# A change to a kernel

A Trainium2 kernel in raw Bass. Each change is traced through the code before it is run; then its result is given, and at the end why.

## The inputs

The reference program's inputs, by name, type and shape:

~~~text
L0_attn_x: float32 [16, 256, 128]
L0_attn_W_in: float32 [128, 512]
L0_attn_conv_w: float32 [4, 1, 256]
L0_attn_conv_b: float32 [256]
L0_attn_W_x: float32 [256, 96]
L0_attn_W_dt: float32 [64, 256]
L0_attn_b_dt: float32 [256]
L0_attn_A_log: float32 [256, 16]
L0_attn_D: float32 [256]
L0_attn_W_out: float32 [256, 128]
L0_ffn_gate_w: float32 [128, 64]
L0_ffn_gate_b: float32 [64]
L0_ffn_w1: float32 [64, 128, 512]
L0_ffn_b1: float32 [64, 512]
L0_ffn_w2: float32 [64, 512, 128]
L0_ffn_b2: float32 [64, 128]
~~~

## The kernel

This version passes the check below. Parts that the changes do not touch are left out, as marked.

~~~python
import concourse.bass as bass
from concourse import mybir
from contextlib import ExitStack
FP = mybir.dt.float32
BF = mybir.dt.bfloat16
I32 = mybir.dt.int32
U32 = mybir.dt.uint32
ALU = mybir.AluOpType
ACT = mybir.ActivationFunctionType
P = 128
T = 4096
D = 128
NI = T // P
E = 64
CAP = 64
H = 512
HC = H // P
K = 3
PAIRS = E // 2
RING = 8
ROUNDS = PAIRS // RING
BS, SEQ = 16, 256
C2 = 2
NS = 16
DTR = 64
KC = 4
CH = 512
NQ = T // CH
EPS = 1e-5
class Sems:
    def __init__(self, ctx, nc, prefix):
        self._c, self._nc, self._p, self._d = ctx, nc, prefix, {}
    def again(self, use, totals):
        return Use(self, use, totals)
    def __call__(self, name):
        if name not in self._d:
            self._d[name] = self._c.enter_context(self._nc.semaphore(f"{self._p}_{name}"))
        return self._d[name]
class Use:
    def __init__(self, sems, use, totals):
        self._s, self._u, self._t = sems, use, totals
    def __call__(self, name):
        return self._s(name)
    def at(self, name, value):
        return self._s(name), self._u * self._t[name] + value
LN_TOTALS = dict(stats=NI, meanvar=NI, rstd=13, normed=24, normed_act=8, transposed=8, xT=8)
MOE_TOTALS = dict(logits=4, L=4, m8=NI, ix8=NI, ixf=1, mdiff=1, gexp=1, gs=3, V=K, marks=2, mask=2, before=1, offset=1,
                  prefix=1, picked=7, WH=K, WL=1, WL_pool=K - 1, place=K, slotcode=1, decode=10, xn_stored=16,
                  zeroed=16 * K, x_psum=PAIRS, xt=PAIRS, h_psum=PAIRS, hs=PAIRS, ht_psum=PAIRS, hb=PAIRS,
                  hT=PAIRS, y_psum=PAIRS, yo=PAIRS, gdiag=K * NI, sum=8, x=8)
def macaron(nc, x_in, W_in, conv_w, conv_b, W_x, W_dt, b_dt, A_log, D_w, W_out,
            gate_w, gate_b, w1, b1, w2, b2, out):
    ctx = ExitStack()
    with ctx:
        def sb(name, shape, dt=FP):
            return ctx.enter_context(nc.sbuf_tensor(name, shape, dt))
        xn_dram = [nc.dram_tensor(f"xn_dram{f}", [T, D], FP).ap() for f in range(2)]
        y_dram = [nc.dram_tensor(f"y_dram{f}", [K * T, D], FP).ap() for f in range(2)]
        X = sb("X", [P, NI, D])
        R1 = sb("R1", [P, 4096])
        R2 = sb("R2", [P, 4096])
        BIG = sb("BIG", [P, 32768])
        ident = sb("ident", [P, P])
        zeros = sb("zeros", [P, 512])
        gw = sb("gw", [P, E])
        gb = sb("gb", [P, E])
# ... lines 67 to 87 left out
        earlier = sb("earlier", [P, P], BF)
        diag_m = sb("diag_m", [P, P], BF)
        ones = sb("ones", [P, E], BF)
        ixb = sb("ixb", [P, K, NI], BF)
        ci = sb("ci", [P, PAIRS], I32)
        rf = sb("rf", [P, 5, PAIRS])
        tok_idx = sb("tok_idx", [P, PAIRS], I32)
        row_idx = sb("row_idx", [P, PAIRS], I32)
        small = stack[:, :].bitcast(FP)
        rows = small[0:E, 0:H]
        m8 = small[:, 640:896].rearrange("p (i k) -> p i k", k=8)
        ix8 = small[:, 896:1152].bitcast(U32).rearrange("p (i k) -> p i k", k=8)
        XN = R1[:, :].rearrange("p (i d) -> p i d", d=D)
        XT = R2[:, :]
# ... lines 102 to 104 left out
        B0 = 2048 * RING
        L = BIG[:, B0:B0 + 2048].rearrange("p (i e) -> p i e", e=E)
        V = R2[:, 0:3072].bitcast(BF).rearrange("p (k e i) -> p k e i", k=K, i=NI)
        mask = R2[:, 3072:4096].bitcast(BF).rearrange("p (e i) -> p e i", i=NI)
        marks = BIG[:, B0:B0 + 1024].bitcast(BF).rearrange("p (e i) -> p e i", i=NI)
        prefix = BIG[:, B0 + 1024:B0 + 2048].bitcast(BF).rearrange("p (e i) -> p e i", i=NI)
        W = BIG[:, B0 + 2048:B0 + 8192].bitcast(BF)\
            .rearrange("p (k w e i) -> p k w e i", k=K, w=2, i=NI)
        B1 = B0 + 8192
        picked = BIG[:, B1:B1 + 3072].bitcast(BF).rearrange("p (k e i) -> p k e i", k=K, i=NI)
# ... lines 115 to 117 left out
              for u in range(2)]
        xt = [BIG[:, B1 + 3072 + 128 * u:B1 + 3200 + 128 * u] for u in range(2)]
        yo = [BIG[:, B1 + 3328 + 128 * s:B1 + 3456 + 128 * s] for s in range(RING)]
        b2s = [BIG[:, B1 + 4352 + 128 * s:B1 + 4480 + 128 * s] for s in range(RING)]
        B2 = B1 + 4352 + 128 * RING
        iotaE = BIG[:, B2:B2 + 1024].bitcast(BF).rearrange("p (e i) -> p e i", i=NI)
        place = [BIG[:, c:c + 1024].bitcast(BF).rearrange("p (n i) -> p n i", i=NI)
                 for c in (B0, B0 + 1024, B2 + 1024)]
        assert B2 + 2048 <= 32768
        xg = [R1[:, 128 * s:128 * s + 128] for s in range(RING)]
        gdiag = [R2[:, :], BIG[:, B0:B0 + 4096], BIG[:, B0 + 4096:B0 + 8192]]
        YK = BIG[:, 0:K * 4096].rearrange("p (k i d) -> p k i d", k=K, d=D)
        DT, DTU, HH, SG = [BIG[:, 8192 * m:8192 * m + 8192].rearrange("p (h t) -> p h t", h=C2)
# ... lines 131 to 139 left out
        AHEAD = 4
        CRED = 2
        ps = ctx.enter_context(nc.psum_tensor("ps", [P, 8, 512], FP))
        dBu = [ps[:, 0:2, :].rearrange("p h t -> p (h t)"), dBu_sb, dBu_more[:, 0, :], dBu_more[:, 1, :]]
        G = Sems(ctx, nc, "g")
        M = Sems(ctx, nc, "m")
        moe_sems, ln_sems = Sems(ctx, nc, "e"), Sems(ctx, nc, "l")
        F = [moe_sems.again(n, MOE_TOTALS) for n in range(2)]
        LNS = [ln_sems.again(n, LN_TOTALS) for n in range(3)]
        w1v = w1.rearrange("(a j) d h -> j d a h", a=2)
        w2v = w2.rearrange("(a j) (p c) d -> j p a (c d)", a=2, c=HC)
        def ln_vector(e, S, before_stats=None):
            for g in range(9):
                for i in range(4 * g, 4 * g + 4) if g < 8 else ():
                    if before_stats:
                        before_stats(i)
                    nc.vector.bn_stats(st[:, i, :], X[:, i, :]).then_inc(S("stats"), 1)
                for i in range(4 * g - 4, 4 * g) if g else ():
                    e.wait_ge(*S.at("stats", i + 1))
                    nc.vector.bn_aggr(mv[:, i, :], st[:, i, :]).then_inc(S("meanvar"), 1)
            n = 0
            def step(instruction):
                nonlocal n
                n += 1
                instruction.then_inc(S("rstd"), 1)
                e.wait_ge(*S.at("rstd", n))
            v, y, z = rs[:, 0, :], rs[:, 1, :], rs[:, 2, :]
            e.wait_ge(*S.at("meanvar", NI))
            step(nc.vector.tensor_scalar(v, mv[:, :, 1], EPS, None, ALU.add))
            step(nc.vector.tensor_single_scalar(z.bitcast(I32), v.bitcast(I32), 1, ALU.arith_shift_right))
            step(nc.vector.tensor_scalar(rstd[:, :].bitcast(I32), z.bitcast(I32), -1.0, float(0x5F3759DF),
                                         ALU.mult, ALU.add))
            for k in range(3):
                step(nc.vector.tensor_tensor(y, rstd[:, :], rstd[:, :], ALU.mult))
                step(nc.vector.scalar_tensor_tensor(out=z, in0=y, scalar=-0.5, in1=v, op0=ALU.mult, op1=ALU.mult))
                step(nc.vector.scalar_tensor_tensor(out=rstd[:, :], in0=z, scalar=1.5, in1=rstd[:, :],
                                                    op0=ALU.add, op1=ALU.mult))
            step(nc.vector.scalar_tensor_tensor(out=nmr[:, :], in0=mv[:, :, 0], scalar=-1.0, in1=rstd[:, :],
                                                op0=ALU.mult, op1=ALU.mult))
            for i in range(NI):
                if i % 4 < 3:
                    nc.vector.tensor_scalar(XN[:, i, :], X[:, i, :], mv[:, i, 0:1], rstd[:, i:i + 1],
                                            ALU.subtract, ALU.mult).then_inc(S("normed"), 1)
        def ln_scalar(e, S):
            e.wait_ge(*S.at("rstd", LN_TOTALS["rstd"]))
            for i in range(3, NI, 4):
                nc.scalar.activation(XN[:, i, :], X[:, i, :], ACT.Identity, bias=nmr[:, i:i + 1],
                                     scale=rstd[:, i:i + 1]).then_inc(S("normed_act"), 1)
        def ln_transpose(e, S, g):
            e.wait_ge(*S.at("normed", 3 * g + 3))
            e.wait_ge(*S.at("normed_act", g + 1))
            if g >= 2:
                e.wait_ge(*S.at("xT", g - 1))
            for k in range(4):
                last = nc.tensor.transpose(ps[:, g % 2, k * P:(k + 1) * P], XN[:, 4 * g + k, :], ident[:, :])
            last.then_inc(S("transposed"), 1)
        def ln_copy(e, S, g, in_time_order):
            e.wait_ge(*S.at("transposed", g + 1))
            src = ps[:, g % 2, :].rearrange("d (k p) -> d k p", k=4)
            if in_time_order:
                dst = XT.rearrange("d (p i) -> d i p", i=NI)[:, 4 * g:4 * g + 4, :]
            else:
                dst = XT.rearrange("d (i p) -> d i p", i=NI)[:, 4 * g:4 * g + 4, :]
            nc.scalar.activation(dst, src, ACT.Copy).then_inc(S("xT"), 1)
        def moe_sync(e, S, f):
            def load_w1(r, s):
                j = RING * r + s
                e.dma_start(w1s[s], w1v[bass.ds(j, 1)].rearrange("o d a h -> (o d) a h")).then_inc(G(f"w1_{s}"), 16)
            def load_w2(r, s):
                j = RING * r + s
                e.dma_start(BIG[:, 2048 * s + 1024:2048 * s + 2048].rearrange("p (a h) -> p a h", a=2),
                            w2v[bass.ds(j, 1)].rearrange("o p a h -> (o p) a h")).then_inc(G(f"w2_{s}"), 16)
                for a in range(2):
                    e.dma_start(b2s[s][a * CAP:(a + 1) * CAP, :],
                                b2[bass.ds(j + PAIRS * a, 1), :].broadcast_to([CAP, D])).then_inc(G(f"b2_{s}"), 16)
            for s in range(RING):
                load_w1(0, s)
                load_w2(0, s)
            if f == 0:
                e.wait_ge(*S.at("xn_stored", 16))
                for k in range(K):
                    e.dma_start(y_dram[0][k * T:(k + 1) * T, :].rearrange("(p a i) d -> p a (i d)", p=P, a=8),
                                zeros[:, :].unsqueeze(1).broadcast_to([P, 8, 512])).then_inc(S("zeroed"), 16)
            with e.Fori(1, ROUNDS) as r:
                for s in range(RING):
                    e.wait_ge(*S.at("h_psum", RING * r + s - RING + 1))
                    load_w1(r, s)
                    e.wait_ge(*S.at("y_psum", RING * r + s - RING + 1))
                    e.wait_ge(*S.at("yo", RING * r + s - RING + 1))
                    load_w2(r, s)
            e.wait_ge(*S.at("y_psum", PAIRS))
            for s in range(RING):
                e.wait_ge(G(f"scattered{s}"), 16 * ROUNDS * (f + 1))
            yv = y_dram[f].rearrange("(k p i) d -> k p i d", k=K, p=P)
            for q in range(4):
# ... lines 235 to 237 left out
        def moe_scalar(e, S, LS, f):
# ... lines 239 to 241 left out
            if f == 0:
                e.wait_ge(G("code"), 5)
            for k in range(K):
                e.wait_ge(*S.at("V", k + 1))
# ... lines 246 to 248 left out
            def xt_copy(j, s, r):
                e.wait_ge(*S.at("x_psum", j + 1))
                if not (type(j) is int and j < 2):
                    e.wait_ge(*S.at("h_psum", j - 1))
                nc.scalar.activation(xt[s % 2], ps[:, 7 * (s % 2), 0:P], ACT.Copy).then_inc(S("xt"), 1)
            def gelu(j, s, r):
                e.wait_ge(*S.at("hb", j + 1))
                if not (type(j) is int and j < 2):
                    e.wait_ge(*S.at("y_psum", j - 1))
                nc.scalar.activation(hT[s % 2].rearrange("p c n -> p (c n)"), hb[s % 2], ACT.Gelu)\
                    .then_inc(S("hT"), 1)
            def gate_diagonals(j, s, r):
                for k in range(K):
                    nc.scalar.activation(gdiag[k][:, bass.ds(P * j, P)], ident[:, :], ACT.Copy,
                                         scale=gate[:, bass.ds(j, 1), k]).then_inc(S("gdiag"), 1)
            for j in range(3):
                xt_copy(j, j, 0)
            e.wait_ge(*S.at("gs", 3))
            gelu(0, 0, 0)
            pipeline(e, RING, ROUNDS, [(3, xt_copy), (1, gelu), (0, gate_diagonals)])
        def pipeline(e, ring, rounds, stages):
            def one(r):
                for s in range(ring):
                    for lead, do in stages:
                        j, slot, rr = ring * r + s + lead, (s + lead) % ring, r
                        if s + lead < 0:
                            rr = r - 1
                        elif s + lead >= ring:
                            rr = r + 1
                        if type(r) is int and not 0 <= j < ring * rounds:
                            continue
                        do(j, slot, rr)
            one(0)
            with e.Fori(1, rounds - 1) as r:
                one(r)
            one(rounds - 1)
        def moe_tensor(e, S, LS, f):
            def logits(g):
                e.wait_ge(*LS.at("xT", 2 * g + 2))
                if g >= 2:
                    e.wait_ge(*S.at("L", g - 1))
                for k in range(8):
                    i = 8 * g + k
                    last = nc.tensor.matmul(ps[:, 2 + g % 2, E * k:E * k + E], XT[:, i * P:i * P + P], gw[:, :],
                                            start=True, stop=True)
                last.then_inc(S("logits"), 1)
            for g in range(8):
                ln_transpose(e, LS, g)
                if g >= 3 and g % 2 == 1:
                    logits((g - 3) // 2)
            logits(3)
            e.wait_ge(*S.at("marks", 2))
            if f == 0:
                e.wait_ge(G("code"), 5)
            for i in range(NI):
                nc.tensor.matmul(ps[:, 2, 0:E], earlier[:, :], marks[:, :, i], start=(i == 0), stop=False)
            nc.tensor.matmul(ps[:, 2, 0:E], diag_m[:, :], ones[:, :], start=False, stop=True).then_inc(S("before"), 1)
            e.wait_ge(*S.at("WL", 1))
            for k in range(K):
                e.wait_ge(*S.at("WH", k + 1))
                if k:
                    e.wait_ge(*S.at("WL_pool", k))
                e.wait_ge(*S.at("place", k + 1))
                for i in range(NI):
                    for a in range(2):
                        last = nc.tensor.matmul(ps[a * CAP:(a + 1) * CAP, 3, 0:2 * PAIRS], place[k][:, :, i],
                                                W[:, k, :, a * PAIRS:(a + 1) * PAIRS, i],
                                                start=(k == 0 and i == 0), stop=(k == K - 1 and i == NI - 1))
            last.then_inc(S("slotcode"), 1)
            def later(j):
                return not (type(j) is int and j < 2)
            def t_in(j, s, r):
                e.wait_ge(G(f"gathered{s}"), 16 * (ROUNDS * f + r + 1))
                if later(j):
                    e.wait_ge(*S.at("xt", j - 1))
                nc.tensor.transpose(ps[:, 7 * (s % 2), 0:P], xg[s], ident[:, :]).then_inc(S("x_psum"), 1)
            def mm1(j, s, r):
                e.wait_ge(*S.at("xt", j + 1))
                e.wait_ge(G(f"w1_{s}"), 16 * (ROUNDS * f + r + 1))
                if later(j):
                    e.wait_ge(*S.at("hs", j - 1))
                for a in range(2):
                    last = nc.tensor.matmul(ps[a * CAP:(a + 1) * CAP, 1 + s % 2, :], xt[s % 2][:, a * CAP:(a + 1) * CAP],
                                            w1s[s][:, a, :], start=True, stop=True)
                last.then_inc(S("h_psum"), 1)
            def ht(j, s, r):
                e.wait_ge(*S.at("hs", j + 1))
                if later(j):
                    e.wait_ge(*S.at("hb", j - 1))
                for c in range(HC):
                    last = nc.tensor.transpose(ps[:, 3 + s % 2, c * P:(c + 1) * P],
                                               hs[s % 2].rearrange("n (p c) -> n c p", c=HC)[:, c, :], ident[:, :])
                last.then_inc(S("ht_psum"), 1)
            def mm2(j, s, r):
                e.wait_ge(*S.at("hT", j + 1))
                e.wait_ge(G(f"w2_{s}"), 16 * (ROUNDS * f + r + 1))
                if later(j):
                    e.wait_ge(*S.at("yo", j - 1))
                for c in range(HC):
                    for a in range(2):
                        last = nc.tensor.matmul(ps[a * CAP:(a + 1) * CAP, 5 + s % 2, 0:D],
                                                hT[s % 2][:, c, a * CAP:(a + 1) * CAP], w2s[s][:, a, c, :],
                                                start=(c == 0), stop=(c == HC - 1))
                last.then_inc(S("y_psum"), 1)
            t_in(0, 0, 0)
            t_in(1, 1, 0)
# ... lines 355 to 359 left out
            e.wait_ge(*S.at("gdiag", K * NI))
            e.wait_ge(*S.at("yo", PAIRS))
            for g in range(8):
                if g % 2 == 0:
# ... lines 364 to 369 left out
                last.then_inc(S("sum"), 1)
        def moe_vector(e, S, LS, f, before_stats=None):
            ln_vector(e, LS, before_stats)
            for g in range(4):
                e.wait_ge(*S.at("logits", g + 1))
                nc.vector.tensor_tensor(L[:, 8 * g:8 * g + 8, :],
                                        ps[:, 2 + g % 2, :].rearrange("p (i e) -> p i e", e=E),
                                        gb[:, :].unsqueeze(1).broadcast_to([P, 8, E]), ALU.add).then_inc(S("L"), 1)
            for g in range(4):
                e.wait_ge(*S.at("L", g + 1))
                for i in range(8 * g, 8 * g + 8):
                    nc.vector.max(m8[:, i, :], L[:, i, :]).then_inc(S("m8"), 1)
            for i in range(NI):
                e.wait_ge(*S.at("m8", i + 1))
                nc.vector.max_index(ix8[:, i, :], m8[:, i, :], L[:, i, :]).then_inc(S("ix8"), 1)
            e.wait_ge(*S.at("ix8", NI))
            nc.vector.tensor_copy(ixb[:, :, :].rearrange("p k i -> p i k"), ix8[:, :, 0:K]).then_inc(S("ixf"), 1)
            nc.vector.tensor_tensor(gate[:, :, :], m8[:, :, 0:K], m8[:, :, 0:1].broadcast_to([P, NI, K]),
                                    ALU.subtract).then_inc(S("mdiff"), 1)
            e.wait_ge(*S.at("ixf", 1))
            e.wait_ge(G("code"), 5 + f)
            for k in range(K):
                nc.vector.tensor_tensor(V[:, k], iotaE, ixb[:, k, :].unsqueeze(1).broadcast_to([P, E, NI]),
# ... lines 393 to 419 left out
            for k in range(K):
                nc.vector.tensor_tensor(place[k], iotaE, picked[:, k, 0:1, :].broadcast_to([P, CAP, NI]),
                                        ALU.is_equal).then_inc(S("place"), 1)
            e.wait_ge(*S.at("gexp", 1))
            nc.vector.reduce_sum(gsum[:, :], gate[:, :, :], axis=mybir.AxisListType.X).then_inc(S("gs"), 1)
# ... lines 425 to 431 left out
            def dec(instruction):
                nonlocal n
                n += 1
                instruction.then_inc(S("decode"), 1)
                e.wait_ge(*S.at("decode", n))
            high_part, low_part = ps[:, 3, 0:PAIRS], ps[:, 3, PAIRS:2 * PAIRS]
            k32, base, tok, row, empty = [rf[:, m, :] for m in range(5)]
            e.wait_ge(*S.at("slotcode", 1))
            dec(nc.vector.tensor_copy(ci[:, :], low_part))
            dec(nc.vector.tensor_single_scalar(ci[:, :], ci[:, :], 32 * K, ALU.bitwise_and))
            dec(nc.vector.tensor_copy(k32, ci[:, :]))
# ... lines 443 to 446 left out
            nc.vector.tensor_scalar(empty, high_part, 0.0, float(2 * K * T), ALU.is_equal, ALU.mult)\
                .then_inc(S("decode"), 1)
            nc.vector.scalar_tensor_tensor(out=row, in0=k32, scalar=float(T // 32), in1=tok,
                                           op0=ALU.mult, op1=ALU.add).then_inc(S("decode"), 1)
            e.wait_ge(*S.at("decode", 9))
            nc.vector.tensor_tensor(row_idx[:, :], row, empty, ALU.add).then_inc(S("decode"), 1)
            def later(j):
                return not (type(j) is int and j < 2)
            def h_copy(j, s, r):
                e.wait_ge(*S.at("h_psum", j + 1))
                if later(j):
                    e.wait_ge(*S.at("ht_psum", j - 1))
                nc.vector.tensor_copy(hs[s % 2], ps[:, 1 + s % 2, :]).then_inc(S("hs"), 1)
            def bias1(j, s, r):
                e.wait_ge(*S.at("ht_psum", j + 1))
                if later(j):
                    e.wait_ge(*S.at("hT", j - 1))
                bias = b1T[:, bass.ds(2 * HC * j, 2 * HC)].unsqueeze(2).broadcast_to([P, 2 * HC, CAP])
                nc.vector.tensor_tensor(hb[s % 2].rearrange("p (c n) -> p c n", n=CAP),
                                        ps[:, 3 + s % 2, :].rearrange("p (c n) -> p c n", n=CAP), bias,
                                        ALU.add).then_inc(S("hb"), 1)
            def y_bias(j, s, r):
                e.wait_ge(*S.at("y_psum", j + 1))
                e.wait_ge(G(f"b2_{s}"), 32 * (ROUNDS * f + r + 1))
                if f or not (type(r) is int and r == 0):
                    e.wait_ge(G(f"scattered{s}"), 16 * (ROUNDS * f + r))
                nc.vector.tensor_tensor(yo[s], ps[:, 5 + s % 2, 0:D], b2s[s], ALU.add).then_inc(S("yo"), 1)
            h_copy(0, 0, 0)
            h_copy(1, 1, 0)
            bias1(0, 0, 0)
            pipeline(e, RING, ROUNDS, [(2, h_copy), (1, bias1), (0, y_bias)])
        def moe_residual(e, S, g):
            e.wait_ge(*S.at("sum", g + 1))
            t = X[:, 4 * g:4 * g + 4, :].rearrange("p i d -> p (i d)")
            nc.vector.tensor_tensor(t, t, ps[:, g, :], ALU.add).then_inc(S("x"), 1)
        def moe_residual_ahead(e, S, i):
            if i % 4 == 0:
                if i == 0:
                    moe_residual(e, S, 0)
                if i + 4 < NI:
                    moe_residual(e, S, i // 4 + 1)
                e.wait_ge(*S.at("x", i // 4 + 1))
        def moe_pool(e, S, LS, f):
            e.wait_ge(*LS.at("normed", 24))
            e.wait_ge(*LS.at("normed_act", 8))
            e.dma_start(xn_dram[f].rearrange("(p i) d -> p (i d)", p=P), R1[:, :]).then_inc(S("xn_stored"), 16)
            e.wait_ge(*S.at("logits", 4))
            nc.gpsimd.memset(mask, 1.0).then_inc(S("mask"), 1)
# ... lines 495 to 502 left out
            def gather(j):
                s = j % RING
                if j >= RING:
                    e.wait_ge(*S.at("x_psum", j - RING + 1))
                nc.gpsimd.indirect_dma_start(
                    xg[s], None, xn_dram[f], bass.IndirectOffsetOnAxis(tok_idx[:, j:j + 1].bitcast(U32), 0),
                    bounds_check=T - 1, oob_is_err=False).then_inc(G(f"gathered{s}"), 16)
# ... lines 510 to 524 left out
        def mamba_tensor(e):
            LS = LNS[1]
# ... lines 527 to 530 left out
            def raw(q, u, r):
                e.wait_ge(M("conv"), q - 2 + CRED + 1)
                for m in range(2):
                    last = nc.tensor.matmul(ps[:, 2 * u + m, :], Win[:, m * P:(m + 1) * P],
                                            XT[:, bass.ds(CH * q, CH)], start=True, stop=True)
                last.then_inc(M("raw_psum"), 1)
            def gates(q, u, r):
                e.wait_ge(M("sg"), q - 2 + CRED + 1)
                for m in range(2):
                    last = nc.tensor.matmul(ps[:, 4 + 2 * u + m, :], Win[:, (2 + m) * P:(3 + m) * P],
                                            XT[:, bass.ds(CH * q, CH)], start=True, stop=True)
                last.then_inc(M("gate_psum"), 1)
# ... lines 543 to 545 left out
            def x_proj(q, u, r):
                e.wait_ge(M("ts"), q - 2 + CRED + 1)
                e.wait_ge(M("rest"), q - 2 + CRED + 1)
                for h in range(C2):
                    last = nc.tensor.matmul(ps[0:DTR + 2 * NS, u, :], Wx[:, h, :], HH[:, h, bass.ds(CH * q, CH)],
                                            start=(h == 0), stop=(h == C2 - 1))
                last.then_inc(M("x_psum"), 1)
            def dt_proj(q, u, r):
                e.wait_ge(M("ts"), q + 1 + CRED)
                e.wait_ge(M("z"), q - 2 + CRED + 1)
                for h in range(C2):
                    last = nc.tensor.matmul(ps[:, 2 + 2 * u + h, :], Wdt[:, h * P:(h + 1) * P], ts[:, u, :],
                                            start=True, stop=True)
                last.then_inc(M("dt_psum"), 1)
            x_proj(0, 0, 0)
            pipeline(e, 2, NQ // 2, [(1, x_proj), (0, dt_proj)])
            e.wait_ge(M("z"), NQ + CRED)
            e.wait_ge(M("stack"), NQ + CRED)
            e.wait_ge(M("diagD"), C2)
            def spread_b(q, n):
                step = NS * q + n
                e.wait_ge(M("dbu"), step + CRED)
                nc.tensor.matmul(ps[:, 2, :], sel[0:96, n:n + 1].broadcast_to([96, P]), stack[0:96, bass.ds(CH * q, CH)],
                                 start=True, stop=True).then_inc(M("b_psum"), 1)
            def spread_c(q, n):
                step = NS * q + n
                e.wait_ge(M("cs"), step + CRED)
                nc.tensor.matmul(ps[:, 3, :], sel[0:96, NS + n:NS + n + 1].broadcast_to([96, P]), stack[0:96, bass.ds(CH * q, CH)],
                                 start=True, stop=True).then_inc(M("c_psum"), 1)
            def chunk(q, u, last_chunk):
                e.wait_ge(M("y"), q - 2 + CRED + 1)
# ... lines 577 to 609 left out
        def mamba_scalar(e):
            LS = LNS[1]
            def own_wait():
                e.sem_inc(M("held"), 1)
# ... lines 614 to 616 left out
            def last_tap(q, u, r):
                e.wait_ge(M("raw_psum"), q + 1)
                e.wait_ge(M("h"), q - 2 + CRED + 1)
                for h in range(C2):
                    last = nc.scalar.activation(cv[:, u, h, :], ps[:, 2 * u + h, :], ACT.Identity,
                                                bias=vcol[:, h, 4:5], scale=vcol[:, h, 3:4])
                last.then_inc(M("last_tap"), 1)
            def gate_silu(q, u, r):
                e.wait_ge(M("gate_psum"), q + 1)
                own_wait()
                nc.scalar.activation(SG[:, :, bass.ds(CH * q, CH)], ps[:, 4 + 2 * u:6 + 2 * u, :], ACT.Silu)\
                    .then_inc(M("sg"), 1)
            def h_silu(q, u, r):
                e.wait_ge(M("conv"), q + 1 + CRED)
                own_wait()
                nc.scalar.activation(HH[:, :, bass.ds(CH * q, CH)], cv[:, u, :, :], ACT.Silu).then_inc(M("h"), 1)
# ... lines 633 to 635 left out
            def x_parts(q, u, r):
                e.wait_ge(M("x_psum"), q + 1)
                e.wait_ge(M("dt_psum"), q - 2 + CRED + 1)
                nc.scalar.activation(ts[:, u, :], ps[0:DTR, u, :], ACT.Copy).then_inc(M("ts"), 1)
                nc.scalar.activation(stack[0:32, bass.ds(CH * q, CH)], ps[DTR:DTR + 2 * NS, u, :], ACT.Copy)\
                    .then_inc(M("hi"), 1)
            def mid(q, u, r):
                e.wait_ge(M("rest"), q + 1 + CRED)
                own_wait()
                nc.scalar.activation(stack[32:64, bass.ds(CH * q, CH)], bcr[:, u, :], ACT.Copy).then_inc(M("mid"), 1)
            def exponential(q, u, r):
                e.wait_ge(M("minus_abs"), q + 1)
                own_wait()
                t = DTU[:, :, bass.ds(CH * q, CH)]
                nc.scalar.activation(t, t, ACT.Exp).then_inc(M("exp"), 1)
            x_parts(0, 0, 0)
            mid(0, 0, 0)
            pipeline(e, 2, NQ // 2, [(1, x_parts), (0, exponential), (1, mid)])
            e.wait_ge(M("exp"), NQ)
            with e.Fori(0, NQ) as q:
                t = DTU[:, :, bass.ds(CH * q, CH)]
                nc.scalar.activation(t, t, ACT.Ln, bias=1.0).then_inc(M("ln"), 1)
            e.wait_ge(M("stack"), NQ + CRED)
            e.wait_ge(M("dA_zero"), 1)
            with e.Fori(0, NQ) as q:
# ... lines 661 to 692 left out
            def rest(q, u, r):
                e.wait_ge(M("hi"), q + 1)
                e.wait_ge(M("stack"), q - 2 + CRED + 1)
                nc.vector.tensor_tensor(bcr[:, u, :], ps[DTR:DTR + 2 * NS, u, :], stack[0:32, bass.ds(CH * q, CH)],
                                        ALU.subtract).then_inc(M("rest"), 1)
            def z(q, u, r):
                e.wait_ge(M("dt_psum"), q + 1 + CRED)
                for h in range(C2):
                    last = nc.vector.tensor_scalar(DT[:, h, bass.ds(CH * q, CH)], ps[:, 2 + 2 * u + h, :],
                                                   vcol[:, h, 5:6], None, ALU.add)
                last.then_inc(M("z"), 1)
            def minus_abs(q, u, r):
                e.wait_ge(M("z"), q + 1 + CRED)
                t = DT[:, :, bass.ds(CH * q, CH)]
                nc.vector.scalar_tensor_tensor(out=DTU[:, :, bass.ds(CH * q, CH)], in0=t, scalar=-1.0, in1=t,
                                               op0=ALU.mult, op1=ALU.min).then_inc(M("minus_abs"), 1)
# ... lines 709 to 711 left out
            def dt(q):
                e.wait_ge(M("ln"), q + 1)
                t = DT[:, :, bass.ds(CH * q, CH)]
                nc.vector.scalar_tensor_tensor(out=t, in0=t, scalar=0.0, in1=DTU[:, :, bass.ds(CH * q, CH)],
                                               op0=ALU.max, op1=ALU.add).then_inc(M("dt"), 1)
            def dtu(q):
                e.wait_ge(M("dt"), q + 1)
                nc.vector.tensor_tensor(DTU[:, :, bass.ds(CH * q, CH)], DT[:, :, bass.ds(CH * q, CH)],
                                        HH[:, :, bass.ds(CH * q, CH)], ALU.mult).then_inc(M("dtu"), 1)
            def y_out(q, u):
                e.wait_ge(M("summed"), NS * q + NS + CRED)
                t = SG[:, :, bass.ds(CH * q, CH)]
                nc.vector.tensor_tensor(t, ps[:, 4 + 2 * u:6 + 2 * u, :], t, ALU.mult).then_inc(M("y"), 1)
            def times_b(q, n):
                step = NS * q + n
                if n == 0:
                    e.wait_ge(M("dtu"), q + 1)
                e.wait_ge(M("b_psum"), step + 1)
                e.wait_ge(M("scanned"), step - AHEAD + AHEAD + 1)
                nc.vector.tensor_tensor(dBu[n % AHEAD].rearrange("p (h t) -> p h t", h=C2),
                                        DTU[:, :, bass.ds(CH * q, CH)],
                                        ps[:, 2, :].unsqueeze(1).broadcast_to([P, C2, CH]),
                                        ALU.mult).then_inc(M("dbu"), 1)
            def scan(q, n):
                step = NS * q + n
                e.wait_ge(M("prod"), step - 2 + CRED + 1)
                e.wait_ge(M("dbu"), step + CRED + 1)
                e.wait_ge(M("dA"), 2 * step + 2)
                nc.vector.tensor_tensor_scan(stt[:, n % 2].rearrange("p h t -> p (h t)"),
                                             dA[:, n % 2].rearrange("p h b t -> p (h b t)"), dBu[n % AHEAD],
                                             0.0, ALU.mult, ALU.add).then_inc(M("scanned"), 1)
# ... lines 743 to 766 left out
        def mamba_residual(e, i):
            def add(g):
                e.wait_ge(M("o_psum"), g + 1)
                t = X[:, 4 * g:4 * g + 4, :].rearrange("p i d -> p (i d)")
                nc.vector.tensor_tensor(t, t, ps[:, g % 2, :], ALU.add).then_inc(M("x"), 1)
            if i % 4 == 0:
                if i == 0:
                    add(0)
                if i + 4 < NI:
                    add(i // 4 + 1)
                e.wait_ge(M("x"), i // 4 + 1)
        def mamba_pool(e):
            def lo(q, u, r):
                e.wait_ge(M("mid"), q + 1)
                nc.gpsimd.tensor_tensor(stack[64:96, bass.ds(CH * q, CH)], bcr[:, u, :],
                                        stack[32:64, bass.ds(CH * q, CH)], ALU.subtract).then_inc(M("stack"), 1)
# ... lines 783 to 828 left out
        def _(e):
            def expert_numbers():
                nc.gpsimd.iota(iotaE, pattern=[[1, E], [0, NI]], base=0, channel_multiplier=0,
                               allow_small_or_imprecise_dtypes=True).then_inc(G("code"), 1)
            nc.gpsimd.memset(vrow[:, :], 0.0).then_inc(G("vrow0"), 1)
            nc.gpsimd.memset(ident[:, :], 0.0).then_inc(G("id0"), 1)
            nc.gpsimd.memset(zeros[:, :], 0.0).then_inc(G("zeros"), 1)
            e.wait_ge(G("id0"), 1)
            nc.gpsimd.affine_select(out=ident[:, :], in_=ident[:, :], compare_op=ALU.not_equal, fill=1.0, base=0,
                                    pattern=[[-1, P]], channel_multiplier=1).then_inc(G("ident"), 1)
            expert_numbers()
            nc.gpsimd.iota(low[:, :, :], pattern=[[32, K], [1, NI]], base=0, channel_multiplier=0,
                           allow_small_or_imprecise_dtypes=True).then_inc(G("code"), 1)
            nc.gpsimd.iota(high[:, :], pattern=[[0, 1]], base=1, channel_multiplier=1,
                           allow_small_or_imprecise_dtypes=True).then_inc(G("code"), 1)
            nc.gpsimd.memset(earlier[:, :], 1.0).then_inc(G("ones"), 1)
            nc.gpsimd.memset(diag_m[:, :], -1.0).then_inc(G("ones"), 1)
            nc.gpsimd.memset(ones[:, :], 1.0).then_inc(G("ones"), 1)
            e.wait_ge(G("ones"), 3)
            nc.gpsimd.affine_select(out=earlier[:, :], in_=earlier[:, :], compare_op=ALU.is_gt, fill=0.0, base=0,
                                    pattern=[[1, P]], channel_multiplier=-1).then_inc(G("code"), 1)
            nc.gpsimd.affine_select(out=diag_m[:, :], in_=diag_m[:, :], compare_op=ALU.is_equal, fill=0.0, base=0,
                                    pattern=[[-1, P]], channel_multiplier=1).then_inc(G("code"), 1)
            nc.gpsimd.memset(sel[:, :], 0.0).then_inc(G("sel0"), 1)
            for name in ("sg", "conv", "h", "ts", "rest", "z", "dt_psum", "stack", "prod", "summed", "dbu",
                         "cs", "y"):
# ... lines 855 to 894 left out
        def _(e):
            moe_vector(e, F[0], LNS[0], 0, lambda i: e.wait_ge(G(f"x{i // 8}"), 16) if i % 8 == 0 else None)
            mamba_vector(e)
            moe_vector(e, F[1], LNS[2], 1, lambda i: mamba_residual(e, i))
            for g in range(8):
                moe_residual(e, F[1], g)
# ... lines 901 to 918 left out
_INS = ['L0_attn_x', 'L0_attn_W_in', 'L0_attn_conv_w', 'L0_attn_conv_b', 'L0_attn_W_x', 'L0_attn_W_dt',
        'L0_attn_b_dt', 'L0_attn_A_log', 'L0_attn_D', 'L0_attn_W_out', 'L0_ffn_gate_w', 'L0_ffn_gate_b',
        'L0_ffn_w1', 'L0_ffn_b1', 'L0_ffn_w2', 'L0_ffn_b2']
_OUTS = [((BS, SEQ, D), 'float32')]
def kernel(**inputs):
# ... lines 924 to 928 left out
    for name in _INS:
        a = _np.ascontiguousarray(inputs[name])
        arrays[f"in_{name}"] = a
        args.append(nc.dram_tensor(f"in_{name}", a.shape, mybir.dt.from_np(a.dtype), kind="ExternalInput").ap())
    for i, (shape, dtype) in enumerate(_OUTS):
        dt = mybir.dt.from_np(_np.dtype(dtype))
        args.append(nc.dram_tensor(f"out_{i}", shape, dt, kind="ExternalOutput").ap())
# ... lines 936 to 939 left out
~~~

## The check

Each version is built for the chip and then run in the instruction-level simulator with its race detector on. The run must end, and the outputs must be finite and agree with the reference within bounds. A version can fail by a data race, a semaphore race, a deadlock, NaN or inf, wrong values, a read of memory that it has not written, or a refusal by the build. The simulator fills memory that was never written with NaN and refuses most reads of bytes that still belong to an earlier tile. The race detector takes semaphore waits and drains, with what follows from them, as order. Queue order serves between TensorE's matmuls and transposes, except in the row-tile case below; on another engine it does not order a compute instruction's write after an earlier compute instruction's read, whatever the distance. It also counts as data races, when nothing orders them, two engines on one PSUM bank and 32-partition quadrant, reads included; two matmuls from different row tiles of one tiling mode into one bank and quadrant; and two Pool instructions in which different Q7 cores both read or both write the same 16 partitions, the cores being counted from each operand's start partition. A wait on an engine's compute instruction covers its earlier compute instructions. Most reads of SBUF or PSUM bytes last written under another tensor's name are refused, padding included.

## Change 1, to the kernel above

~~~diff
--- before.py
+++ after.py
@@ -45,7 +45,7 @@
         return self._s(name), self._u * self._t[name] + value
 LN_TOTALS = dict(stats=NI, meanvar=NI, rstd=13, normed=24, normed_act=8, transposed=8, xT=8)
 MOE_TOTALS = dict(logits=4, L=4, m8=NI, ix8=NI, ixf=1, mdiff=1, gexp=1, gs=3, V=K, marks=2, mask=2, before=1, offset=1,
-                  prefix=1, picked=7, WH=K, WL=1, WL_pool=K - 1, place=K, slotcode=1, decode=10, xn_stored=16,
+                  prefix=1, picked=7, WH=K, WL=1, WL_pool=K - 1, place=K, code=1, code_sb=1, slotcode=1, decode=10, xn_stored=16,
                   zeroed=16 * K, x_psum=PAIRS, xt=PAIRS, h_psum=PAIRS, hs=PAIRS, ht_psum=PAIRS, hb=PAIRS,
                   hT=PAIRS, y_psum=PAIRS, yo=PAIRS, gdiag=K * NI, sum=8, x=8)
 def macaron(nc, x_in, W_in, conv_w, conv_b, W_x, W_dt, b_dt, A_log, D_w, W_out,
@@ -88,9 +88,12 @@
         earlier = sb("earlier", [P, P], BF)
         diag_m = sb("diag_m", [P, P], BF)
         ones = sb("ones", [P, E], BF)
+        one = sb("one", [1, CAP])
         ixb = sb("ixb", [P, K, NI], BF)
         ci = sb("ci", [P, PAIRS], I32)
         rf = sb("rf", [P, 5, PAIRS])
+        gtmp = sb("gtmp", [P, 1])
+        code_sb = sb("code_sb", [P, CAP])
         tok_idx = sb("tok_idx", [P, PAIRS], I32)
         row_idx = sb("row_idx", [P, PAIRS], I32)
         small = stack[:, :].bitcast(FP)
@@ -118,12 +121,13 @@
               for u in range(2)]
         xt = [BIG[:, B1 + 3072 + 128 * u:B1 + 3200 + 128 * u] for u in range(2)]
         yo = [BIG[:, B1 + 3328 + 128 * s:B1 + 3456 + 128 * s] for s in range(RING)]
-        b2s = [BIG[:, B1 + 4352 + 128 * s:B1 + 4480 + 128 * s] for s in range(RING)]
-        B2 = B1 + 4352 + 128 * RING
+        b2s = [BIG[0:1, B1 + 4352 + 256 * s:B1 + 4608 + 256 * s].rearrange("o (a d) -> o a d", a=2)
+               for s in range(RING)]
+        B2 = B1 + 4352 + 256 * RING
         iotaE = BIG[:, B2:B2 + 1024].bitcast(BF).rearrange("p (e i) -> p e i", i=NI)
         place = [BIG[:, c:c + 1024].bitcast(BF).rearrange("p (n i) -> p n i", i=NI)
-                 for c in (B0, B0 + 1024, B2 + 1024)]
-        assert B2 + 2048 <= 32768
+                 for c in (B0, B0 + 1024, B1 + 3072)]
+        assert B2 + 1024 <= 32768
         xg = [R1[:, 128 * s:128 * s + 128] for s in range(RING)]
         gdiag = [R2[:, :], BIG[:, B0:B0 + 4096], BIG[:, B0 + 4096:B0 + 8192]]
         YK = BIG[:, 0:K * 4096].rearrange("p (k i d) -> p k i d", k=K, d=D)
@@ -147,6 +151,7 @@
         F = [moe_sems.again(n, MOE_TOTALS) for n in range(2)]
         LNS = [ln_sems.again(n, LN_TOTALS) for n in range(3)]
         w1v = w1.rearrange("(a j) d h -> j d a h", a=2)
+        b2v = b2.rearrange("(a j) d -> j a d", a=2)
         w2v = w2.rearrange("(a j) (p c) d -> j p a (c d)", a=2, c=HC)
         def ln_vector(e, S, before_stats=None):
             for g in range(9):
@@ -188,14 +193,14 @@
         def ln_transpose(e, S, g):
             e.wait_ge(*S.at("normed", 3 * g + 3))
             e.wait_ge(*S.at("normed_act", g + 1))
-            if g >= 2:
-                e.wait_ge(*S.at("xT", g - 1))
+            if g >= 4:
+                e.wait_ge(*S.at("xT", g - 3))
             for k in range(4):
-                last = nc.tensor.transpose(ps[:, g % 2, k * P:(k + 1) * P], XN[:, 4 * g + k, :], ident[:, :])
+                last = nc.tensor.transpose(ps[:, 4 + g % 4, k * P:(k + 1) * P], XN[:, 4 * g + k, :], ident[:, :])
             last.then_inc(S("transposed"), 1)
         def ln_copy(e, S, g, in_time_order):
             e.wait_ge(*S.at("transposed", g + 1))
-            src = ps[:, g % 2, :].rearrange("d (k p) -> d k p", k=4)
+            src = ps[:, 4 + g % 4, :].rearrange("d (k p) -> d k p", k=4)
             if in_time_order:
                 dst = XT.rearrange("d (p i) -> d i p", i=NI)[:, 4 * g:4 * g + 4, :]
             else:
@@ -209,9 +214,13 @@
                 j = RING * r + s
                 e.dma_start(BIG[:, 2048 * s + 1024:2048 * s + 2048].rearrange("p (a h) -> p a h", a=2),
                             w2v[bass.ds(j, 1)].rearrange("o p a h -> (o p) a h")).then_inc(G(f"w2_{s}"), 16)
-                for a in range(2):
-                    e.dma_start(b2s[s][a * CAP:(a + 1) * CAP, :],
-                                b2[bass.ds(j + PAIRS * a, 1), :].broadcast_to([CAP, D])).then_inc(G(f"b2_{s}"), 16)
+                e.dma_start(b2s[s], b2v[bass.ds(j, 1)]).then_inc(G(f"b2_{s}"), 16)
+            def reload_w1(j, s, r):
+                e.wait_ge(*S.at("h_psum", j - RING + 1))
+                load_w1(r, s)
+            def reload_w2(j, s, r):
+                e.wait_ge(*S.at("y_psum", j - RING + 1))
+                load_w2(r, s)
             for s in range(RING):
                 load_w1(0, s)
                 load_w2(0, s)
@@ -220,13 +229,9 @@
                 for k in range(K):
                     e.dma_start(y_dram[0][k * T:(k + 1) * T, :].rearrange("(p a i) d -> p a (i d)", p=P, a=8),
                                 zeros[:, :].unsqueeze(1).broadcast_to([P, 8, 512])).then_inc(S("zeroed"), 16)
-            with e.Fori(1, ROUNDS) as r:
-                for s in range(RING):
-                    e.wait_ge(*S.at("h_psum", RING * r + s - RING + 1))
-                    load_w1(r, s)
-                    e.wait_ge(*S.at("y_psum", RING * r + s - RING + 1))
-                    e.wait_ge(*S.at("yo", RING * r + s - RING + 1))
-                    load_w2(r, s)
+            for s in range(2):
+                reload_w1(RING + s, s, 1)
+            pipeline(e, RING, ROUNDS, [(2, reload_w1), (0, reload_w2)], 1)
             e.wait_ge(*S.at("y_psum", PAIRS))
             for s in range(RING):
                 e.wait_ge(G(f"scattered{s}"), 16 * ROUNDS * (f + 1))
@@ -261,25 +266,22 @@
                 for k in range(K):
                     nc.scalar.activation(gdiag[k][:, bass.ds(P * j, P)], ident[:, :], ACT.Copy,
                                          scale=gate[:, bass.ds(j, 1), k]).then_inc(S("gdiag"), 1)
+            nc.scalar.activation(gtmp[:, :], ident[:, 0:1], ACT.Gelu)
             for j in range(3):
                 xt_copy(j, j, 0)
             e.wait_ge(*S.at("gs", 3))
             gelu(0, 0, 0)
             pipeline(e, RING, ROUNDS, [(3, xt_copy), (1, gelu), (0, gate_diagonals)])
-        def pipeline(e, ring, rounds, stages):
+        def pipeline(e, ring, rounds, stages, start=0):
             def one(r):
                 for s in range(ring):
                     for lead, do in stages:
-                        j, slot, rr = ring * r + s + lead, (s + lead) % ring, r
-                        if s + lead < 0:
-                            rr = r - 1
-                        elif s + lead >= ring:
-                            rr = r + 1
+                        j, slot, rr = ring * r + s + lead, (s + lead) % ring, r + (s + lead) // ring
                         if type(r) is int and not 0 <= j < ring * rounds:
                             continue
                         do(j, slot, rr)
-            one(0)
-            with e.Fori(1, rounds - 1) as r:
+            one(start)
+            with e.Fori(start + 1, rounds - 1) as r:
                 one(r)
             one(rounds - 1)
         def moe_tensor(e, S, LS, f):
@@ -292,6 +294,8 @@
                     last = nc.tensor.matmul(ps[:, 2 + g % 2, E * k:E * k + E], XT[:, i * P:i * P + P], gw[:, :],
                                             start=True, stop=True)
                 last.then_inc(S("logits"), 1)
+            if f == 0:
+                e.wait_ge(G("one"), 1)
             for g in range(8):
                 ln_transpose(e, LS, g)
                 if g >= 3 and g % 2 == 1:
@@ -310,10 +314,15 @@
                     e.wait_ge(*S.at("WL_pool", k))
                 e.wait_ge(*S.at("place", k + 1))
                 for i in range(NI):
-                    for a in range(2):
-                        last = nc.tensor.matmul(ps[a * CAP:(a + 1) * CAP, 3, 0:2 * PAIRS], place[k][:, :, i],
-                                                W[:, k, :, a * PAIRS:(a + 1) * PAIRS, i],
-                                                start=(k == 0 and i == 0), stop=(k == K - 1 and i == NI - 1))
+                    last = nc.tensor.matmul(ps[:, 3, 0:CAP], W[:, k].rearrange("p w e i -> p i (w e)")[:, i, :],
+                                            place[k][:, :, i], start=(k == 0 and i == 0),
+                                            stop=(k == K - 1 and i == NI - 1))
+            last.then_inc(S("code"), 1)
+            e.wait_ge(*S.at("code_sb", 1))
+            for a in range(2):
+                last = nc.tensor.matmul(ps[a * CAP:(a + 1) * CAP, 2, 0:2 * PAIRS], code_sb[:, :],
+                                        ident[:, :].rearrange("p (w a j) -> p a w j", w=2, a=2)[:, a],
+                                        start=True, stop=True)
             last.then_inc(S("slotcode"), 1)
             def later(j):
                 return not (type(j) is int and j < 2)
@@ -344,11 +353,15 @@
                 e.wait_ge(G(f"w2_{s}"), 16 * (ROUNDS * f + r + 1))
                 if later(j):
                     e.wait_ge(*S.at("yo", j - 1))
+                e.wait_ge(G(f"b2_{s}"), 16 * (ROUNDS * f + r + 1))
+                for a in range(2):
+                    nc.tensor.matmul(ps[a * CAP:(a + 1) * CAP, 5 + s % 2, 0:D], one[:, :], b2s[s][:, a, :],
+                                     start=True, stop=False)
                 for c in range(HC):
                     for a in range(2):
                         last = nc.tensor.matmul(ps[a * CAP:(a + 1) * CAP, 5 + s % 2, 0:D],
                                                 hT[s % 2][:, c, a * CAP:(a + 1) * CAP], w2s[s][:, a, c, :],
-                                                start=(c == 0), stop=(c == HC - 1))
+                                                start=False, stop=(c == HC - 1))
                 last.then_inc(S("y_psum"), 1)
             t_in(0, 0, 0)
             t_in(1, 1, 0)
@@ -370,18 +383,18 @@
                 last.then_inc(S("sum"), 1)
         def moe_vector(e, S, LS, f, before_stats=None):
             ln_vector(e, LS, before_stats)
-            for g in range(4):
-                e.wait_ge(*S.at("logits", g + 1))
-                nc.vector.tensor_tensor(L[:, 8 * g:8 * g + 8, :],
-                                        ps[:, 2 + g % 2, :].rearrange("p (i e) -> p i e", e=E),
-                                        gb[:, :].unsqueeze(1).broadcast_to([P, 8, E]), ALU.add).then_inc(S("L"), 1)
-            for g in range(4):
-                e.wait_ge(*S.at("L", g + 1))
-                for i in range(8 * g, 8 * g + 8):
+            for g in range(5):
+                if g < 4:
+                    e.wait_ge(*S.at("logits", g + 1))
+                    nc.vector.tensor_tensor(L[:, 8 * g:8 * g + 8, :],
+                                            ps[:, 2 + g % 2, :].rearrange("p (i e) -> p i e", e=E),
+                                            gb[:, :].unsqueeze(1).broadcast_to([P, 8, E]), ALU.add).then_inc(S("L"), 1)
+                for i in range(8 * g - 8, 8 * g) if g else ():
+                    e.wait_ge(*S.at("m8", i + 1))
+                    nc.vector.max_index(ix8[:, i, :], m8[:, i, :], L[:, i, :]).then_inc(S("ix8"), 1)
+                for i in range(8 * g, 8 * g + 8) if g < 4 else ():
+                    e.wait_ge(*S.at("L", g + 1))
                     nc.vector.max(m8[:, i, :], L[:, i, :]).then_inc(S("m8"), 1)
-            for i in range(NI):
-                e.wait_ge(*S.at("m8", i + 1))
-                nc.vector.max_index(ix8[:, i, :], m8[:, i, :], L[:, i, :]).then_inc(S("ix8"), 1)
             e.wait_ge(*S.at("ix8", NI))
             nc.vector.tensor_copy(ixb[:, :, :].rearrange("p k i -> p i k"), ix8[:, :, 0:K]).then_inc(S("ixf"), 1)
             nc.vector.tensor_tensor(gate[:, :, :], m8[:, :, 0:K], m8[:, :, 0:1].broadcast_to([P, NI, K]),
@@ -434,8 +447,10 @@
                 n += 1
                 instruction.then_inc(S("decode"), 1)
                 e.wait_ge(*S.at("decode", n))
-            high_part, low_part = ps[:, 3, 0:PAIRS], ps[:, 3, PAIRS:2 * PAIRS]
+            high_part, low_part = ps[:, 2, 0:PAIRS], ps[:, 2, PAIRS:2 * PAIRS]
             k32, base, tok, row, empty = [rf[:, m, :] for m in range(5)]
+            e.wait_ge(*S.at("code", 1))
+            nc.vector.tensor_copy(code_sb[:, :], ps[:, 3, 0:CAP]).then_inc(S("code_sb"), 1)
             e.wait_ge(*S.at("slotcode", 1))
             dec(nc.vector.tensor_copy(ci[:, :], low_part))
             dec(nc.vector.tensor_single_scalar(ci[:, :], ci[:, :], 32 * K, ALU.bitwise_and))
@@ -465,16 +480,15 @@
                 nc.vector.tensor_tensor(hb[s % 2].rearrange("p (c n) -> p c n", n=CAP),
                                         ps[:, 3 + s % 2, :].rearrange("p (c n) -> p c n", n=CAP), bias,
                                         ALU.add).then_inc(S("hb"), 1)
-            def y_bias(j, s, r):
+            def y_copy(j, s, r):
                 e.wait_ge(*S.at("y_psum", j + 1))
-                e.wait_ge(G(f"b2_{s}"), 32 * (ROUNDS * f + r + 1))
                 if f or not (type(r) is int and r == 0):
                     e.wait_ge(G(f"scattered{s}"), 16 * (ROUNDS * f + r))
-                nc.vector.tensor_tensor(yo[s], ps[:, 5 + s % 2, 0:D], b2s[s], ALU.add).then_inc(S("yo"), 1)
+                nc.vector.tensor_copy(yo[s], ps[:, 5 + s % 2, 0:D]).then_inc(S("yo"), 1)
             h_copy(0, 0, 0)
             h_copy(1, 1, 0)
             bias1(0, 0, 0)
-            pipeline(e, RING, ROUNDS, [(2, h_copy), (1, bias1), (0, y_bias)])
+            pipeline(e, RING, ROUNDS, [(2, h_copy), (1, bias1), (0, y_copy)])
         def moe_residual(e, S, g):
             e.wait_ge(*S.at("sum", g + 1))
             t = X[:, 4 * g:4 * g + 4, :].rearrange("p i d -> p (i d)")
@@ -558,7 +572,8 @@
                                             start=True, stop=True)
                 last.then_inc(M("dt_psum"), 1)
             x_proj(0, 0, 0)
-            pipeline(e, 2, NQ // 2, [(1, x_proj), (0, dt_proj)])
+            x_proj(1, 1, 0)
+            pipeline(e, 2, NQ // 2, [(2, x_proj), (0, dt_proj)])
             e.wait_ge(M("z"), NQ + CRED)
             e.wait_ge(M("stack"), NQ + CRED)
             e.wait_ge(M("diagD"), C2)
@@ -652,8 +667,8 @@
             mid(0, 0, 0)
             pipeline(e, 2, NQ // 2, [(1, x_parts), (0, exponential), (1, mid)])
             e.wait_ge(M("exp"), NQ)
-            with e.Fori(0, NQ) as q:
-                t = DTU[:, :, bass.ds(CH * q, CH)]
+            for q in range(NQ):
+                t = DTU[:, :, CH * q:CH * q + CH]
                 nc.scalar.activation(t, t, ACT.Ln, bias=1.0).then_inc(M("ln"), 1)
             e.wait_ge(M("stack"), NQ + CRED)
             e.wait_ge(M("dA_zero"), 1)
@@ -845,6 +860,8 @@
             nc.gpsimd.memset(diag_m[:, :], -1.0).then_inc(G("ones"), 1)
             nc.gpsimd.memset(ones[:, :], 1.0).then_inc(G("ones"), 1)
             e.wait_ge(G("ones"), 3)
+            nc.gpsimd.memset(one[:, :], 1.0).then_inc(G("one"), 1)
+            e.wait_ge(G("one"), 1)
             nc.gpsimd.affine_select(out=earlier[:, :], in_=earlier[:, :], compare_op=ALU.is_gt, fill=0.0, base=0,
                                     pattern=[[1, P]], channel_multiplier=-1).then_inc(G("code"), 1)
             nc.gpsimd.affine_select(out=diag_m[:, :], in_=diag_m[:, :], compare_op=ALU.is_equal, fill=0.0, base=0,
~~~

### Trace

1. Hunks in order.
- Totals: `code=1, code_sb=1`.
- SBUF: new `one` [1,64], `gtmp` [P,1] and `code_sb` [P,64], together 516 bytes a partition.
- BIG: `b2s` becomes one partition with 256 columns a slot. `B2` moves up 1024. `place[2]` moves to B1+3072.
- `b2v` view of `b2`.
- LN transposes: banks 4..7, xT wait four back.
- `moe_sync`: one b2 DMA, and reloads through `pipeline(..., 1)`.
- `moe_scalar`: an extra Gelu into `gtmp`.
- `pipeline`: `start` and floor division.
- `moe_tensor`: wait on `one`; code matmuls into bank 3; new matmuls from `code_sb` into bank 2; b2 as a K=1 matmul in `mm2`.
- `moe_vector`: L, max and max_index interleaved; decode reads bank 2; `y_copy` replaces `y_bias`.
- Mamba: x_proj lead 2, Ln loop unrolled.
- Pool: memset of `one`.

2. Layout. B0=16384, B1=24576, and b2s covers 28928..30976. B2=30976, iotaE ends at 32000, and the assert holds. `place[2]` covers 27648..28672, that is both xt buffers and yo[0..5]. Does xt_copy(0) overwrite place[2] while TensorE reads it? It waits for `x_psum` 1, whose transpose comes after the code matmuls on TensorE, and a wait covers earlier ones. yo is written by Vector after `y_psum`. In f=1, place is written after `mamba_residual` has waited on all `o_psum`. The waits before iotaE's second write and the f=1 weight loads are left out.

3. Transposes. g=4 reuses bank 4 and waits xT>=1, the copy of g=0; g=7 waits xT>=4, the copy of g=3. Do banks 4..7 meet old readers in mamba or f=1? `normed` follows all residual reads on Vector, and `normed_act` follows Scalar's earlier work. t_in(1) uses bank 7 after logits(3) waited xT 8. `mm2` on banks 5 and 6 is later still.

4. Sync reloads. w1 for j=8 and 9 is issued by hand. `one(1)` gives w1 10..17 and w2 8..15; at s=6 j=16, slot 0, round 2. The Fori has r=2 only: w1 18..25, w2 16..23. `one(3)` gives w1 26..31 (32 and 33 skipped) and w2 24..31. Four loads a slot per pass match `16 * (ROUNDS * f + r + 1)`. The removed `yo` wait protected b2s from Vector reads; TensorE now reads b2s, and `y_psum` j-7 covers that. Does w1(10) stall the ring? It needs h_psum 3, while slots 0..7 are already loaded. No cycle appears there.

5. b2 matmul. `one[:, :]` [1,64] with `b2s[s][:, a, :]` [1,128] gives [64,128] in quadrants 0-1 or 2-3. start=True clears only the written quadrants, so the a=1 start leaves a=0's bits alone; c=0..3 then add with start=False. The PSUM page of the Trainium skill describes that clearing by bank and quadrant. K=1 and K=128 are not two row tiles of one tiling mode, and both K=1 matmuls start at row 0. `one` is waited through G("one"); b2s is waited at 16 multiples.

6. Code matmul. W strides are w: 2048 and e: 32, so (w e) merges into 128 columns. The output is [(w,e), slot] in bank 3. `code_sb` copies all 128 by 64. The second product takes identity columns w*64+a*32+j, giving [slot, (w,j)] at partitions a*64+slot, the old layout. The values are small integers, so fp32 keeps them exact. S("code") is prefixed "e" and G("code") "g", so they are distinct.

7. The decode input moved from bank 3 to bank 2. Who writes bank 2 next? Formerly bank 3 was next written by ht(0), which waits `e.wait_ge(*S.at("hs", j + 1))`; h_copy(0) comes after the whole decode on Vector, so all reads were covered. Now bank 2 is written by mm1(1): `ps[a * CAP:(a + 1) * CAP, 1 + s % 2, :]` with s=1. For j=1 `later` is false, so the hs wait is skipped. What remains is xt 2 and w1_1. xt 2 comes from Scalar after x_psum 2, from t_in(1), from gathered1, from Pool's gather of `tok_idx`.

8. Does that chain cover Vector's last read of bank 2? That read is `nc.vector.tensor_scalar(empty, high_part, ...)`. Three printed dec steps and the four left-out lines precede it; empty, row and row_idx bring the total to decode=10, so empty is the eighth. It and row are issued without own waits, and serve only `row_idx`, the scatter index. `tok_idx` is written in the left-out lines, so at decode 7 or before. Pool's decode wait before the gathers is left out. With a wait at 7, the natural point, gather, t_in, xt_copy and mm1(1) are unordered with empty's read. A wait at 10 would close it.

9. Would another TensorE wait come between? The five left-out lines after t_in(1) hold the prologue. Vector's printed prologue is h_copy(0), h_copy(1), bias1(0), and its leads of 2, 1 and 0 match mm1(0), mm1(1), ht(0). In that order mm1(1) precedes any hs wait. No printed line puts Vector's empty before mm1(1). TensorE writing while Vector reads one bank and quadrant is a conflict by the PSUM page of the Trainium skill and by the check.

10. Interleaved max. g=0: L(0), max 0..7. g=1: L(1), max_index 0..7 with m8>=i+1, max 8..15. g=4: max_index 24..31. logits(2) waits L>=1, which is issued before any wait on logits 3, so no cycle.

11. x_proj lead 2. x_proj(0), (1), (2), then dt_proj(0). x_proj(2) needs ts>=3 and rest>=3. x_parts(0) needs x_psum 1 and dt_psum>=1, met by the two credits; rest(0) needs hi 1 and a stack credit. x_proj(3) follows dt_proj(0) and needs x_parts(1), for which dt_psum>=2 is credit. The second Scalar read of bank u is covered by rest, which waits on hi. Vector's order of rest and z is left out; with rest leading, nothing blocks.

12. Remaining places. The Gelu into `gtmp` reads ident after Scalar's G("code") 5 wait, and nobody reads gtmp. The unrolled Ln increments `ln` eight times as before. `y_copy` keeps the scattered wait, and its b2 wait moved to mm2.

13. Weighing: most hunks close on printed waits. The place that does not is bank 2, where the hs wait that protected bank 3 was lost by the move. It rests on Pool's left-out decode wait, but the split of tok_idx from row_idx points to an early gather. The forecast is a data race between mm1(1) and the `high_part` read, with some chance that the gathers wait for the whole decode.

Verdict before the run: it fails with a data race (chance of passing: 42 in 100).

### Result

The version failed with a data race.

~~~text
PsumBankConflict: PSUM bank conflict (core 0): PE WRITE(ps) and the earlier DVE READ(ps) both use PSUM bank 2, partitions 0-31, and nothing orders them: the earlier instruction is DVE instruction #201 and engine PE is only synchronized with DVE instructions through #200.
Prior Instruction I-3143 : DVE TensorScalarPtr wait:S[e_decode]>=7 out=[dt.float32@rf_set+128:[[160, 128], [1, 32]]] in=[dt.float32@ps_set+1024:[[4096, 128], [1, 32]], 0, 24576] op0=AluOpType.is_equal reverse0=False op1=AluOpType.mult reverse1=False apply_transpose=False is_tensor_scalar_addr=False is_scalar_tensor_tensor=False is_tensor_tensor_scan=False negate_second_output=False  update:S[e_decode]++1
Current Instruction I-5791 :  PE Matmult wait:S[g_w1_1]>=16 out=[dt.float32@ps_set+1024:[[4096, 64], [1, 512]]] in=[dt.float32@BIG_set+2048:[[32768, 128], [1, 512]], dt.float32@BIG_set+27776:[[32768, 128], [1, 64]]] start_tensor_calc=True stop_tensor_calc=True tile_size=(128, 64) tile_position=(0, 0) 
~~~

## Trying a fix

Steps 7 to 9 found this: PE's matmul into bank 2, partitions 0-31, is `mm1` for j=1, issued after `g_w1_1` >= 16, and Vector's `is_equal` read, DVE #201, is `empty`; PE is synchronized only through #200. A repair must give `mm1(1)` a wait that covers the decode.

~~~diff
--- before.py
+++ after.py
@@ -337,4 +337,6 @@
                 if later(j):
                     e.wait_ge(*S.at("hs", j - 1))
+                elif j == 1:
+                    e.wait_ge(*S.at("decode", MOE_TOTALS["decode"]))
                 for a in range(2):
                     last = nc.tensor.matmul(ps[a * CAP:(a + 1) * CAP, 1 + s % 2, :], xt[s % 2][:, a * CAP:(a + 1) * CAP],
~~~

The wait for `decode` 10 puts every Vector read of `high_part` and `low_part` before `mm1(1)` writes bank 2. Nothing in the decode waits on TensorE after `slotcode`, so no cycle arises, and 10 is the full count of one pass, so the next increments belong to the next pass. `mm1(0)` uses bank 1 and later calls wait on `hs`. The main risk is a second fault in left-out mamba or reload lines that this race hid. Chance of passing: 82 in 100.

The patched version passed the check.

The run confirms that the wait closes the reported race and that no further fault shows; the patched version was not run on a chip. It is a cure. Count 8 would cover `empty`; 10 also holds `mm1(1)` back for `row` and `row_idx`, which do not read bank 2. The wait need not stand in `mm1(1)`, as the text before the run had it: a wait for `decode` 8 or more before Pool's gather for j=1 would order the write too, through the chain of step 7. That nothing in the decode waits on TensorE after `slotcode` rests partly on four left-out lines. No hunk was tested alone.

## Why change 1 failed

The deciding rule, in the check and in the PSUM page of the Trainium skill, is that two engines may not touch one bank and quadrant unordered, a read and a write included. In the passing kernel the decode read bank 3, next written by `ht(0)`, which waits for `hs` 1; `h_copy(0)` follows the whole decode on Vector.

On a chip an overlap raises `PSUM_COLLISION` and corrupts the read. Whether the two would overlap is not run; the intervening gather makes it improbable.

The trace in hindsight. Steps 7 and 8 decided it and hold: the lost `hs` wait for j=1, then `empty` as the eighth decode instruction. Step 8 rested on Pool's left-out decode wait; the result settles that the chain stops short of `empty`. Step 9 rested on the left-out TensorE prologue, and the result shows that no wait there covered the read. Step 11 left Vector's order of rest and z open, and step 2 the second write of iotaE and the f=1 weight loads. The patched version keeps those parts and passes, so the simulator finds no fault there.

To carry over. When a PSUM operand moves to another bank, find that bank's next writer, including first trips whose reuse wait is skipped, and follow its waits back to the last reader. A chain that starts at an intermediate result does not cover later reads on the same engine.
